# A change to a kernel

A Trainium2 kernel in raw Bass. Each change is traced through the code before it is run; then its result is given, and at the end why.

## The inputs

From the reference program:

~~~python
kernel_name = 'mk_hybrid_d1_jaxref_r4_156df9'
~~~

The reference program's inputs, by name, type and shape:

~~~text
L0_attn_a_x: float32 [2, 2048, 256]
L0_attn_a_Wq: float32 [16, 256, 16]
L0_attn_a_Wk: float32 [16, 256, 16]
L0_attn_a_Wv: float32 [16, 256, 16]
L0_attn_b_in_proj_w: float32 [8, 1024, 256]
L0_attn_b_conv_w: float32 [8, 512, 1, 4]
L0_attn_b_conv_b: float32 [8, 512]
L0_attn_b_out_proj_w: float32 [8, 256, 512]
L0_attn_b_router_w1: float32 [128, 256]
L0_attn_b_router_w2: float32 [8, 128]
L0_ffn_weight: float32 [256, 256]
~~~

## The kernel

This version passes the check below. Parts that the changes do not touch are left out, as marked.

~~~python
from contextlib import ExitStack
import numpy as np
import concourse.bass as bass
from concourse import mybir
F32 = mybir.dt.float32
F32R = mybir.dt.float32r
BF16 = mybir.dt.bfloat16
ALU = mybir.AluOpType
ACT = mybir.ActivationFunctionType
AX = mybir.AxisListType
P = 128
BATCH, SEQ, EMB = 2, 2048, 256
TOK = BATCH * SEQ
TILES = TOK // P
SBLK = TOK // 512
KC = EMB // P
HEADS, DH = 16, 16
# ... lines 18 to 23 left out
EPS = 1e-5
# ... lines 25 to 31 left out
def steps(eng, n):
    yield 0
    with eng.Fori(1, n) as i:
        yield i
def first(i):
    return isinstance(i, int) and i == 0
class Chain:
    def __init__(self, eng, sem, base=0):
        self.eng, self.sem, self.base, self.n = eng, sem, base, 0
    def __call__(self, ins):
# ... lines 42 to 203 stand in the diff
    for kb, (b, q) in enumerate(blocks):
        units = 4 * (q + 1)
        nb, nq = blocks[(kb + 1) % len(blocks)]
        maxes = [("max", nb, nq, qt, pair, ch) for qt in range(4) for pair in range(GRP // 2) for ch in range(nq + 1)]
        slots = GRP * units
        done = 0
        for u in range(units):
            for h in range(GRP):
# ... lines 212 to 224 left out
def phase_attention(nc, env, qk_parts, max_rows):
    with ExitStack() as ctx:
        def sb(name, shape, dt=F32):
            return ctx.enter_context(nc.sbuf_tensor("at_" + name, shape, dt))
        sem = env["sem"]
        ident, identb, mask_q, mask_k = env["ident"], env["identb"], env["mask_q"], env["mask_k"]
        res, v_all = env["res"], env["v_all"]
# ... lines 232 to 259 left out
        o_copied, turned, turn_chain = sem("at_o_copied"), sem("at_turned"), sem("at_turn_chain")
# ... lines 261 to 263 left out
        with nc.Block() as block:
            @block.sync
            def _(sp):
# ... lines 267 to 284 left out
            def _(pool):
                for b in range(BATCH):
                    pool.memset(vb[b][:, :, :, DH:], 1.0).then_inc(v_ones, 1)
                for g in steps(pool, NGRP):
                    for b in range(BATCH):
                        if not first(g):
                            pool.wait_ge(valued, item_end(b, g))
                        for t in range(KTILES):
                            ins = pool.tensor_copy(vb[b][:, t, :, 0:DH], v_all[:, b * KTILES + t, bass.ts(g, GRP), :])
                        ins.then_inc(v_copied[b], 1)
            @block.tensor
            def _(pe):
# ... lines 297 to 323 left out
                with pe.Fori(0, NGRP) as g:
                    s = m = v = n_lift = n_turn = 0
                    for step in order:
# ... lines 327 to 364 left out
                        else:
# ... lines 366 to 369 left out
                            ins.then_inc(turned, 1)
                            n_turn += 1
            @block.scalar
            def _(act):
                with act.Fori(0, NGRP) as g:
                    s = v = n = 0
                    for kind, b, q, u, h in [o for o in order if o[0] in ("score", "value")]:
# ... lines 377 to 385 left out
                        else:
                            v += 1
                            if u == 4 * q + 3:
                                act.wait_ge(valued, g * n_value + v)
                                if n:
                                    act.wait_ge(turned, g * n_block + n)
                                act.activation(o_t[:], ps_o[:], ACT.Copy).then_inc(o_copied, 1)
                                n += 1
            @block.vector
            def _(dve):
                def max_step(step, m, base):
                    _, b, q, qt, pair, ch = step
# ... lines 398 to 401 left out
                def lift(b, q, count, chain_base, max_base):
# ... lines 403 to 408 left out
                    dve.tensor_tensor(nm3[:, :, 2], nm_r[:], nm3[:, :, 1], ALU.subtract).then_inc(nm_ready, 1)
# ... lines 410 to 417 left out
                with dve.Fori(0, NGRP) as g:
                    m = n_lift = n_turn = 0
                    for step in order:
# ... lines 421 to 428 left out
                        elif kind == "turn":
                            dve.wait_ge(turned, g * n_block + n_turn + 1)
# ... lines 431 to 437 left out
                            link(dve.tensor_tensor(r, r, gain[:].rearrange("p t h d -> p t (h d)"), ALU.add))
                            n_turn += 1
def transposed_block(res, s):
    return res[:, bass.ts(s, 4), :].rearrange("p t d -> p (t d)").rearrange("p (c q) -> p c q", c=KC)
def phase_ffn(nc, env, name, w_t, untranspose, out=None):
    with ExitStack() as ctx:
        def sb(n, shape, dt=F32):
            return ctx.enter_context(nc.sbuf_tensor(f"{name}_{n}", shape, dt))
        def ps(n, shape):
# ... lines 447 to 472 stand in the diff
                sp.dma_start(w_raw[:], w_t.rearrange("(c p) n -> p c n", p=P)).then_inc(loaded, 16)
# ... lines 474 to 496 stand in the diff
                link(dve.tensor_scalar(nhalf[:], scale[:], -0.5, None, ALU.mult))
# ... lines 498 to 525 stand in the diff
                    for s in range(SBLK):
                        if s:
                            pe.wait_ge(joined, s)
                        for t in range(4):
                            for c in range(KC):
# ... lines 531 to 556 stand in the diff
            return ctx.enter_context(nc.sbuf_tensor("rt_" + n, shape, dt))
        def ps(n, shape):
            return ctx.enter_context(nc.psum_tensor("rt_" + n, shape, F32))
# ... lines 560 to 572 stand in the diff
        cand = sb("cand", [P, TILES, EXPERTS])
        pick1 = sb("pick1", [P, TILES, EXPERTS])
# ... lines 575 to 592 stand in the diff
                sp.dma_start(w1_raw[:], w1_t.rearrange("(c p) n -> p c n", p=P)).then_inc(loaded, 16)
                sp.dma_start(w2[:], w2_t).then_inc(loaded, 16)
                sp.wait_ge(comb_copied, 1)
                for half in range(2):
                    dst = comb_t[half * 16:(half + 1) * 16].rearrange("a e t -> (a e) t")
                    sp.dma_start(dst, comb_tt[:, half]).then_inc(stored, 16)
                sp.wait_ge(stored, 32)
            @block.gpsimd
# ... lines 601 to 638 stand in the diff
                def pick(out, top):
                    link(dve.tensor_reduce(top[:], lg[:], AX.X, ALU.max))
                    link(dve.tensor_tensor(out[:], lg[:], wide(top), ALU.not_equal))
                    link(dve.scalar_tensor_tensor(out=out[:], in0=out[:], scalar=float(EXPERTS), in1=idx[:],
                                                  op0=ALU.mult, op1=ALU.add))
                    link(dve.tensor_reduce(m2[:], out[:], AX.X, ALU.min))
                    link(dve.tensor_tensor(out[:], out[:], wide(m2), ALU.is_equal))
                link(dve.tensor_copy(lg[:], ps_l[:]))
                link(dve.tensor_reduce(m1[:], lg[:], AX.X, ALU.max))
                dve.tensor_tensor(cand[:], lg[:], wide(m1), ALU.subtract).then_inc(shifted, 1)
                dve.wait_ge(shifted, 1)
                pick(pick1, m1)
                link(dve.scalar_tensor_tensor(out=lg[:], in0=pick1[:], scalar=NEG, in1=lg[:],
                                              op0=ALU.mult, op1=ALU.add))
                pick(pick2, m1)
                link(dve.tensor_tensor(pick1[:], pick1[:], pick2[:], ALU.add))
                dve.wait_ge(exp_done, 1)
                link(dve.tensor_tensor(ex[:], ex[:], pick1[:], ALU.mult))
                link(dve.tensor_reduce(m1[:], ex[:], AX.X, ALU.add))
                link(dve.reciprocal(m2[:], m1[:]))
# ... lines 659 to 707 stand in the diff
            return ctx.enter_context(nc.sbuf_tensor("mx_" + n, shape, dt))
        def ps(n, shape):
            return ctx.enter_context(nc.psum_tensor("mx_" + n, shape, F32))
        def sem(n):
            return env["sem"]("mx_" + n)
        res, ht_hi, ht_lo = env["res"], env["ht_hi"], env["ht_lo"]
        WIN, WOUT = KC * 2 * INNER, CCH * EMB
# ... lines 715 to 717 left out
        w_raw = sb("w_raw", [P, WIN + WOUT])
        w_hi = sb("w_hi", [P, 2, WIN + WOUT], F32R)
        w_lo = sb("w_lo", [P, 2, WIN + WOUT], F32R)
# ... lines 721 to 730 left out
        part = sb("part", [P, KC, 512])
# ... lines 732 to 740 left out
        w_hi_done, w_lo_done, hist_zero = sem("w_hi"), sem("w_lo"), sem("hist_zero")
        x_made, z_made, o_made = sem("x_made"), sem("z_made"), sem("o_made")
        x_copied, gated, silu_done, hi_done = sem("x_copied"), sem("gated"), sem("silu"), sem("hi")
        tap, mul_done, lo_done = sem("tap"), sem("mul"), sem("lo")
        hist_done, weighted, added = sem("hist"), sem("weighted"), sem("added")
# ... lines 746 to 754 left out
        with nc.Block() as block:
            @block.sync
            def _(sp):
                sp.dma_start(cw[:], conv_w).then_inc(c_loaded, 16)
                sp.dma_start(cb[:], conv_b).then_inc(c_loaded, 16)
                sp.dma_start(keep[:], keep_hist).then_inc(c_loaded, 16)
                def load_weights(e):
                    sp.dma_start(w_raw[:, 0:WIN].rearrange("p (c n) -> p c n", c=KC),
                                 win_t[bass.ds(e, 1)].rearrange("a (c p) n -> p (a c) n", p=P)).then_inc(w_loaded, 16)
                    sp.dma_start(w_raw[:, WIN:].rearrange("p (c n) -> p c n", c=CCH),
                                 wout_t[bass.ds(e, 1)].rearrange("a (c p) n -> p (a c) n", p=P)).then_inc(w_loaded, 16)
                def turn(pair, last):
                    for par, e, s, j, n, prev in walk(sp, pair):
                        if isinstance(s, int) and s == 0:
                            sp.wait_ge(w_lo_done, (e + 1) * CCH)
                            load_weights(EXPERTS - 1 if last and par else e + 1)
                        sp.wait_ge(weighted, n + 1)
                        src = comb_t[bass.ds(s * 4, 4), bass.ds(e, 1), :].rearrange("a e t -> e a t")
                        sp.dma_start(comb[:, j].rearrange("p (a t) -> p a t", a=4), src.to_broadcast([P, 4, P]))\
                          .then_inc(comb_loaded[j], 16)
                load_weights(0)
                with sp.Fori(0, EXPERTS // 2 - 1) as pair:
                    turn(pair, False)
                turn(EXPERTS // 2 - 1, True)
            @block.tensor
            def _(pe):
                pe.sem_inc(o_made, ACT_BUFS)
                def gated_in(par, e, s, j, n, c):
# ... lines 783 to 786 left out
                    for out, made, freed, col in ((ps_x, x_made, x_copied, INNER), (ps_z, z_made, gated, 0)):
                        pe.wait_ge(freed, k + 1)
                        i = 0
                        for kc in range(KC):
                            hi, lo = (w_in(w, par, kc, col + c * P) for w in (w_hi, w_lo))
# ... lines 792 to 920 left out
                def low(n, c):
                    k = n * CCH + c
                    pool.wait_ge(hi_done, k + 1)
                    pool.tensor_tensor(act_lo[:, c], act_x[:, c % 2], act_hi[:, c].bitcast(F32), ALU.subtract)\
                        .then_inc(lo_done, 1)
# ... lines 926 to 949 left out
def transformer(nc, x, wq_t, wk_t, wv_t, win_t, conv_w, conv_b, wout_t, w1_t, w2_t, wf_t,
                identity, identity_b, mask_q, mask_k, max_rows, ones, keep_hist, out):
    qk_parts = nc.dram_tensor("qk_parts", [2, 3, EMB, TOK], BF16, kind="Internal").ap()
    comb_t = nc.dram_tensor("comb_t", [TILES, EXPERTS, P], F32, kind="Internal").ap()
    with ExitStack() as ctx:
        def keep(name, shape, dt=F32):
            return ctx.enter_context(nc.sbuf_tensor("sb_" + name, shape, dt))
        env = {"sem": lambda name: ctx.enter_context(nc.semaphore(name))}
        consts = {"ident": (identity, F32, P), "ones": (ones, F32, P), "identb": (identity_b, BF16, P),
                  "mask_q": (mask_q, BF16, P), "mask_k": (mask_k, BF16, P)}
        for name, (_, dt, n) in consts.items():
            env[name] = keep(name, [P, n], dt)
        env["res"] = keep("res", [P, TILES, EMB])
        env["const_loaded"], env["const_dmas"] = env["sem"]("const_loaded"), len(consts)
        with nc.Block() as block:
            @block.sync
            def _(sp):
                for name, (src, _, _) in consts.items():
                    sp.dma_start(env[name][:], src).then_inc(env["const_loaded"], 16)
                sp.wait_ge(env["const_loaded"], len(consts) * 16)
        with ExitStack() as attention:
            env["v_all"] = attention.enter_context(nc.sbuf_tensor("v_all", [P, TILES, HEADS, DH], F32))
# ... lines 972 to 975 left out
            env["ht_hi"] = mixture.enter_context(nc.sbuf_tensor("ht_hi", [P, KC, TOK], F32R))
            env["ht_lo"] = mixture.enter_context(nc.sbuf_tensor("ht_lo", [P, KC, TOK], F32R))
# ... lines 978 to 1013 left out
~~~

## The check

Each version is built for the chip and then run in the instruction-level simulator with its race detector on. The run must end, and the outputs must be finite and agree with the reference within bounds. A version can fail by a data race, a semaphore race, a deadlock, NaN or inf, wrong values, a read of memory that it has not written, or a refusal by the build. The simulator fills memory that was never written with NaN and refuses most reads of bytes that still belong to an earlier tile.

## Change 1, to the kernel above

~~~diff
--- before.py
+++ after.py
@@ -42,162 +42,223 @@
         ins.then_inc(self.sem, 1)
         self.n += 1
         self.eng.wait_ge(self.sem, self.base + self.n)
-def layernorm_stats(dve, x, work, link, var_ready, sqrt_done, k):
-    stats, mean, ve, rstd, tmp = work["stats"], work["mean"], work["ve"], work["rstd"], work["tmp"]
-    with dve.Fori(0, TILES) as i:
-        dve.bn_stats(stats[:, i, :], x[:, i, :]).then_inc(work["stats_sem"], 1)
-    dve.wait_ge(work["stats_sem"], TILES * (k + 1))
-    even, odd = stats[:, :, 1], stats[:, :, 4]
-    link(dve.tensor_tensor(mean[:], even, odd, ALU.add))
-    link(dve.tensor_scalar(mean[:], mean[:], 0.5, None, ALU.mult))
-    link(dve.tensor_tensor(tmp[:], even, odd, ALU.subtract))
-    link(dve.scalar_tensor_tensor(out=tmp[:], in0=tmp[:], scalar=0.25, in1=tmp[:], op0=ALU.mult, op1=ALU.mult))
-    link(dve.tensor_tensor(ve[:], stats[:, :, 2], stats[:, :, 5], ALU.add))
-    link(dve.scalar_tensor_tensor(out=ve[:], in0=ve[:], scalar=1.0 / EMB, in1=tmp[:], op0=ALU.mult, op1=ALU.add))
-    link(dve.tensor_scalar(ve[:], ve[:], EPS, None, ALU.add))
-    dve.tensor_copy(rstd[:], ve[:]).then_inc(var_ready, 1)
-    dve.wait_ge(sqrt_done, k + 1)
-    link(dve.reciprocal(rstd[:], work["root"][:]))
-    link(dve.tensor_tensor(tmp[:], rstd[:], rstd[:], ALU.mult))
-    link(dve.tensor_tensor(tmp[:], tmp[:], ve[:], ALU.mult))
-    link(dve.tensor_scalar(tmp[:], tmp[:], -0.5, 1.5, ALU.mult, ALU.add))
-    link(dve.tensor_tensor(rstd[:], rstd[:], tmp[:], ALU.mult))
-def layernorm_root(act, work, var_ready, sqrt_done, k):
-    act.wait_ge(var_ready, k + 1)
-    act.activation(work["root"][:], work["rstd"][:], ACT.Sqrt).then_inc(sqrt_done, 1)
-def layernorm_buffers(sb, sem, name):
-    w = {"stats": sb(name + "_stats", [P, TILES, 6])}
-    for n in ("mean", "ve", "rstd", "tmp", "root"):
-        w[n] = sb(f"{name}_{n}", [P, TILES])
-    w["stats_sem"] = sem(name + "_stats_sem")
-    return w
+def pipeline(eng, step):
+    with eng.Fori(0, SBLK // 2 - 1) as h:
+        for j in range(2):
+            step(h * 2 + j, j, True, False)
+    step(SBLK - 2, 0, False, False)
+    step(SBLK - 1, 1, False, True)
+class Norm:
+    def __init__(self, env, name, sb, ps, used=None, per=1, outputs=None):
+        sem = env["sem"]
+        self.used, self.per = used, per
+        self.env, self.res, self.outputs = env, env["res"], outputs
+        self.stats = sb("stats", [P, 2, 4, 6])
+        self.mean, self.var, self.tmp = (sb(n, [P, 2, 4]) for n in ("mean", "var", "tmp"))
+        self.rstd, self.root, self.sq, self.scaled = (sb(n, [P, 2, 4]) for n in ("rstd", "root", "sq", "scaled"))
+        self.eps, self.nhalf, self.threehalf, self.power = (sb("n_" + n, [P, 4]) for n in ("eps", "nhalf", "threehalf", "power"))
+        self.xn = sb("xn", [P, 2, 4, EMB])
+        if outputs is None:
+            self.xt_hi = sb("xt_hi", [P, 2, KC, 512], F32R)
+            self.xt_lo = sb("xt_lo", [P, 2, KC, 512], F32R)
+        self.ps_t = ps("ps_t", [P, KC, 512])
+        for n in ("var_chain", "var_ready", "root_chain", "root_done", "normed", "transposed", "high_done",
+                  "low_done", "set"):
+            setattr(self, n + "_s", sem(f"{name}_{n}"))
+    def hi(self, i, j):
+        return self.xt_hi[:, j] if self.outputs is None else self.outputs[0][:, :, bass.ds(i * 512, 512)]
+    def lo(self, i, j):
+        return self.xt_lo[:, j] if self.outputs is None else self.outputs[1][:, :, bass.ds(i * 512, 512)]
+    def constants(self, pool):
+        for buf, value in ((self.eps, EPS), (self.nhalf, -0.5), (self.threehalf, 1.5), (self.power, -0.5)):
+            pool.memset(buf[:], value).then_inc(self.set_s, 1)
+        pool.wait_ge(self.set_s, 4)
+    def root_of(self, pool, i, j):
+        link = Chain(pool, self.root_chain_s, i * 6)
+        y, sq, sc = self.root[:, j], self.sq[:, j], self.scaled[:, j]
+        pool.wait_ge(self.var_ready_s, i + 1)
+        link(pool.tensor_tensor(sc, self.var[:, j], self.eps[:], ALU.add))
+        link(pool.tensor_tensor(y, sc, self.power[:], ALU.pow))
+        link(pool.tensor_tensor(sq, y, y, ALU.mult))
+        link(pool.tensor_tensor(sq, sq, sc, ALU.mult))
+        link(pool.tensor_tensor(sq, sq, self.nhalf[:], ALU.mult))
+        link(pool.tensor_tensor(sq, sq, self.threehalf[:], ALU.add))
+        pool.tensor_tensor(self.rstd[:, j], y, sq, ALU.mult).then_inc(self.root_done_s, 1)
+    def norm(self, dve, i, j):
+        link = Chain(dve, self.var_chain_s, i * 6)
+        st = self.stats[:, j]
+        for t in range(4):
+            ins = dve.bn_stats(st[:, t], self.res[:, i * 4 + t, :])
+        link(ins)
+        even, odd = st[:, :, 1], st[:, :, 4]
+        mean, var, tmp = self.mean[:, j], self.var[:, j], self.tmp[:, j]
+        link(dve.tensor_tensor(mean, even, odd, ALU.add))
+        link(dve.tensor_scalar(mean, mean, 0.5, None, ALU.mult))
+        link(dve.tensor_tensor(tmp, even, odd, ALU.subtract))
+        link(dve.scalar_tensor_tensor(out=tmp, in0=tmp, scalar=0.25, in1=tmp, op0=ALU.mult, op1=ALU.mult))
+        link(dve.tensor_tensor(var, st[:, :, 2], st[:, :, 5], ALU.add))
+        dve.scalar_tensor_tensor(out=var, in0=var, scalar=1.0 / EMB, in1=tmp, op0=ALU.mult, op1=ALU.add)\
+           .then_inc(self.var_ready_s, 1)
+    def apply(self, dve, i, j):
+        dve.wait_ge(self.root_done_s, i + 1)
+        dve.wait_ge(self.transposed_s, i + 1)
+        for t in range(4):
+            ins = dve.tensor_scalar(self.xn[:, j, t], self.res[:, i * 4 + t, :], self.mean[:, j, t:t + 1],
+                                    self.rstd[:, j, t:t + 1], ALU.subtract, ALU.mult)
+        ins.then_inc(self.normed_s, 1)
+    def turn(self, pe, i, j):
+        pe.wait_ge(self.normed_s, i + 1)
+        pe.wait_ge(self.low_done_s, i + 1)
+        for c in range(KC):
+            for t in range(4):
+                ins = pe.transpose(self.ps_t[:, c, t * P:(t + 1) * P], self.xn[:, j, t, c * P:(c + 1) * P],
+                                   self.env["ident"][:])
+        ins.then_inc(self.transposed_s, 1)
+    def high(self, act, i, j):
+        act.wait_ge(self.transposed_s, i + 1 + 2)
+        if self.used is not None:
+            act.wait_ge(self.used, (i + 1) * self.per)
+        act.activation(self.hi(i, j), self.ps_t[:], ACT.Copy).then_inc(self.high_done_s, 1)
+    def low(self, dve, i, j):
+        dve.wait_ge(self.high_done_s, i + 1)
+        dve.tensor_tensor(self.lo(i, j), self.ps_t[:], self.hi(i, j).bitcast(F32), ALU.subtract)\
+           .then_inc(self.low_done_s, 1)
+    def wait_parts(self, pe, i):
+        pe.wait_ge(self.low_done_s, i + 1 + 1)
 def phase_project(nc, env, x, wq_t, wk_t, wv_t, qk_parts):
     with ExitStack() as ctx:
         def sb(name, shape, dt=F32):
             return ctx.enter_context(nc.sbuf_tensor("pj_" + name, shape, dt))
-        sem = env["sem"]
-        ident = env["ident"]
+        def ps(name, shape):
+            return ctx.enter_context(nc.psum_tensor("pj_" + name, shape, F32))
+        def sem(name):
+            return env["sem"]("pj_" + name)
         res, v_all = env["res"], env["v_all"]
-        ln = layernorm_buffers(sb, sem, "ln1")
         w_raw = sb("w_raw", [P, 3, KC, EMB])
         w_hi = sb("w_hi", [P, 3, KC, EMB], F32R)
         w_lo = sb("w_lo", [P, 3, KC, EMB], F32R)
-        xn = sb("xn", [P, 4, EMB])
-        xt_hi = sb("xt_hi", [P, KC, 512], F32R)
-        xt_lo = sb("xt_lo", [P, KC, 512], F32R)
-        part = sb("part", [P, 4, 3, 512], BF16)
+        part = sb("part", [P, 2, 4, 3, 512], BF16)
         rest = sb("rest", [P, 4, 512])
-        ps_t = ctx.enter_context(nc.psum_tensor("pj_ps_t", [P, KC, 512], F32))
-        ps_p = ctx.enter_context(nc.psum_tensor("pj_ps_p", [P, 6, 512], F32))
-        loaded_x, loaded_w, loaded_c = sem("pj_loaded_x"), sem("pj_loaded_w"), env["const_loaded"]
-        var_ready, sqrt_done = sem("pj_var"), sem("pj_sqrt")
-        w_hi_done, w_lo_done = sem("pj_w_hi"), sem("pj_w_lo")
-        normed, transposed = sem("pj_normed"), sem("pj_transposed")
-        hi_done, lo_done, projected = sem("pj_hi"), sem("pj_lo"), sem("pj_projected")
-        first_done, rest_done, mid_done, low_done = sem("pj_first"), sem("pj_rest"), sem("pj_mid"), sem("pj_low")
-        v_done, stored, chain = sem("pj_v_done"), sem("pj_stored"), sem("pj_chain")
+        ps_p = ps("ps_p", [P, 6, 512])
+        loaded_x, loaded_w, loaded_c = sem("loaded_x"), sem("loaded_w"), env["const_loaded"]
+        w_hi_done, w_lo_done = sem("w_hi"), sem("w_lo")
+        projected, first_done, rest_done, mid_done, low_done = (
+            sem("projected"), sem("first"), sem("rest"), sem("mid"), sem("low"))
+        norm = Norm(env, "pj_n", sb, ps, projected, 6)
+        v_done, stored = sem("v_done"), [sem("stored0"), sem("stored1")]
         with nc.Block() as block:
             @block.sync
             def _(sp):
+                for j in range(2):
+                    sp.sem_inc(stored[j], 64)
                 xv = x.rearrange("b (n p) d -> p (b n) d", p=P)
-                sp.dma_start(res[:, 0:TILES // 2, :], xv[:, 0:TILES // 2, :]).then_inc(loaded_x, 16)
-                sp.dma_start(res[:, TILES // 2:, :], xv[:, TILES // 2:, :]).then_inc(loaded_x, 16)
-                for j, w in enumerate((wq_t, wk_t, wv_t)):
-                    sp.dma_start(w_raw[:, j], w.rearrange("(c p) n -> p c n", p=P)).then_inc(loaded_w, 16)
-                for s in steps(sp, SBLK):
+                for s in range(SBLK):
+                    sp.dma_start(res[:, 4 * s:4 * s + 4, :], xv[:, 4 * s:4 * s + 4, :]).then_inc(loaded_x, 16)
+                    if s < 3:
+                        w = (wq_t, wk_t, wv_t)[s]
+                        sp.dma_start(w_raw[:, s], w.rearrange("(c p) n -> p c n", p=P)).then_inc(loaded_w, 16)
+                def step(i, p, more, last):
                     for j in range(4):
-                        sp.wait_ge(first_done, s * 4 + j + 1)
-                        sp.wait_ge(mid_done, s * 4 + j + 1)
-                        sp.wait_ge(low_done, s * 4 + j + 1)
-                        dst = qk_parts[j // 2, :, (j % 2) * P:(j % 2 + 1) * P, bass.ts(s, 512)]
-                        sp.dma_start(dst.rearrange("a p t -> p a t"), part[:, j]).then_inc(stored, 16)
-                sp.wait_ge(stored, SBLK * 4 * 16)
+                        sp.wait_ge(mid_done, i * 4 + j + 1)
+                        sp.wait_ge(low_done, i * 4 + j + 1 + 4)
+                        dst = qk_parts[j // 2, :, (j % 2) * P:(j % 2 + 1) * P, bass.ds(i * 512, 512)]
+                        sp.dma_start(dst.rearrange("a p t -> p a t"), part[:, p, j]).then_inc(stored[p], 16)
+                pipeline(sp, step)
+                for j in range(2):
+                    sp.wait_ge(stored[j], (SBLK // 2 + 1) * 64)
             @block.scalar
             def _(act):
+                act.sem_inc(v_done, 2)
                 act.wait_ge(loaded_w, 48)
                 act.activation(w_hi[:], w_raw[:], ACT.Copy).then_inc(w_hi_done, 1)
-                layernorm_root(act, ln, var_ready, sqrt_done, 0)
-                for s in steps(act, SBLK):
-                    act.wait_ge(transposed, s + 1)
-                    if not first(s):
-                        act.wait_ge(projected, s * 6)
-                    act.activation(xt_hi[:], ps_t[:], ACT.Copy).then_inc(hi_done, 1)
+                norm.high(act, 0, 0)
+                def step(i, p, more, last):
+                    if not last:
+                        norm.high(act, i + 1, 1 - p)
+                    act.wait_ge(stored[p], (i - p) * 32 + 64)
                     for j in range(4):
-                        act.wait_ge(projected, s * 6 + j + 1)
-                        if not first(s):
-                            act.wait_ge(stored, (s * 4) * 16)
-                        act.activation(part[:, j, 0], ps_p[:, j], ACT.Copy).then_inc(first_done, 1)
+                        act.wait_ge(projected, i * 6 + j + 1 + 12)
+                        act.activation(part[:, p, j, 0], ps_p[:, j], ACT.Copy).then_inc(first_done, 1)
+                    for j in range(2):
+                        act.wait_ge(projected, i * 6 + j + 5 + 12)
+                        act.activation(v_all[:, bass.ds(i * 4 + 2 * j, 2), :, :].rearrange("p a h d -> p (a h d)"),
+                                       ps_p[:, 4 + j], ACT.Copy).then_inc(v_done, 1)
                     for j in range(4):
-                        act.wait_ge(rest_done, s * 4 + j + 1)
-                        act.activation(part[:, j, 1], rest[:, j], ACT.Copy).then_inc(mid_done, 1)
-                    for j in range(2):
-                        act.wait_ge(projected, s * 6 + 5 + j)
-                        act.activation(v_all[:, bass.ds(s * 4 + 2 * j, 2), :, :].rearrange("p a h d -> p (a h d)"),
-                                       ps_p[:, 4 + j], ACT.Copy).then_inc(v_done, 1)
+                        act.wait_ge(rest_done, i * 4 + j + 1 + 4)
+                        act.activation(part[:, p, j, 1], rest[:, j], ACT.Copy).then_inc(mid_done, 1)
+                pipeline(act, step)
             @block.gpsimd
             def _(pool):
-                for s in steps(pool, SBLK):
+                pool.sem_inc(low_done, 4)
+                norm.constants(pool)
+                norm.root_of(pool, 0, 0)
+                norm.root_of(pool, 1, 1)
+                def step(i, p, more, last):
+                    if more:
+                        norm.root_of(pool, i + 2, p)
                     for j in range(4):
-                        pool.wait_ge(mid_done, s * 4 + j + 1)
-                        pool.tensor_tensor(part[:, j, 2], rest[:, j], part[:, j, 1], ALU.subtract).then_inc(low_done, 1)
+                        pool.wait_ge(mid_done, i * 4 + j + 1)
+                        pool.tensor_tensor(part[:, p, j, 2], rest[:, j], part[:, p, j, 1], ALU.subtract)\
+                            .then_inc(low_done, 1)
+                pipeline(pool, step)
             @block.vector
             def _(dve):
-                link = Chain(dve, chain)
-                dve.wait_ge(loaded_x, 32)
+                dve.sem_inc(rest_done, 4)
+                for i in range(2):
+                    dve.wait_ge(loaded_x, 16 * (i + 1))
+                    norm.norm(dve, i, i)
+                    norm.apply(dve, i, i)
                 dve.wait_ge(w_hi_done, 1)
                 dve.tensor_tensor(w_lo[:], w_raw[:], w_hi[:].bitcast(F32), ALU.subtract).then_inc(w_lo_done, 1)
-                layernorm_stats(dve, res, ln, link, var_ready, sqrt_done, 0)
-                for s in steps(dve, SBLK):
-                    if not first(s):
-                        dve.wait_ge(transposed, s)
-                    for t in range(4):
-                        i = s * 4 + t
-                        ins = dve.tensor_scalar(xn[:, t], res[:, i, :], ln["mean"][:, bass.ds(i, 1)],
-                                                ln["rstd"][:, bass.ds(i, 1)], ALU.subtract, ALU.mult)
-                    ins.then_inc(normed, 1)
-                    dve.wait_ge(hi_done, s + 1)
-                    dve.tensor_tensor(xt_lo[:], ps_t[:], xt_hi[:].bitcast(F32), ALU.subtract).then_inc(lo_done, 1)
+                norm.low(dve, 0, 0)
+                dve.wait_ge(loaded_x, 16 * SBLK)
+                def step(i, p, more, last):
+                    if not last:
+                        norm.low(dve, i + 1, 1 - p)
+                    if more:
+                        norm.norm(dve, i + 2, p)
                     for j in range(4):
-                        dve.wait_ge(first_done, s * 4 + j + 1)
-                        if not first(s):
-                            dve.wait_ge(low_done, s * 4 - 3 + j)
-                        dve.tensor_tensor(rest[:, j], ps_p[:, j], part[:, j, 0], ALU.subtract).then_inc(rest_done, 1)
+                        dve.wait_ge(first_done, i * 4 + j + 1)
+                        dve.wait_ge(low_done, i * 4 + j + 1)
+                        dve.tensor_tensor(rest[:, j], ps_p[:, j], part[:, p, j, 0], ALU.subtract).then_inc(rest_done, 1)
+                        if j == 0 and more:
+                            norm.apply(dve, i + 2, p)
+                pipeline(dve, step)
             @block.tensor
             def _(pe):
+                pe.sem_inc(norm.transposed_s, 2)
+                pe.sem_inc(norm.low_done_s, 1)
+                pe.sem_inc(projected, 12)
                 pe.wait_ge(loaded_c, env["const_dmas"] * 16)
+                norm.turn(pe, 0, 0)
                 pe.wait_ge(w_lo_done, 1)
-                for s in steps(pe, SBLK):
-                    pe.wait_ge(normed, s + 1)
-                    if not first(s):
-                        pe.wait_ge(lo_done, s)
-                    for c in range(KC):
-                        for t in range(4):
-                            ins = pe.transpose(ps_t[:, c, t * P:(t + 1) * P], xn[:, t, c * P:(c + 1) * P], ident[:])
-                    ins.then_inc(transposed, 1)
-                    pe.wait_ge(lo_done, s + 1)
+                def step(i, p, more, last):
+                    if not last:
+                        norm.turn(pe, i + 1, 1 - p)
+                    norm.wait_parts(pe, i)
+                    hi, lo = norm.xt_hi[:, p], norm.xt_lo[:, p]
                     for j in range(4):
-                        if not first(s):
-                            pe.wait_ge(rest_done, s * 4 - 3 + j)
+                        pe.wait_ge(rest_done, i * 4 + j + 1)
                         n = 0
                         for c in range(KC):
                             cols = slice((j % 2) * P, (j % 2 + 1) * P)
-                            for a, b in ((w_hi, xt_hi), (w_hi, xt_lo), (w_lo, xt_hi)):
+                            for a, b in ((w_hi, hi), (w_hi, lo), (w_lo, hi)):
                                 ins = pe.matmul(ps_p[:, j], a[:, j // 2, c, cols], b[:, c],
                                                 start=(n == 0), stop=(n == 3 * KC - 1))
                                 n += 1
                         ins.then_inc(projected, 1)
                     for j in range(2):
-                        if not first(s):
-                            pe.wait_ge(v_done, s * 2 - 1 + j)
+                        pe.wait_ge(v_done, i * 2 + j + 1)
                         for t in range(2):
                             n = 0
                             tok = slice((2 * j + t) * P, (2 * j + t + 1) * P)
                             for c in range(KC):
-                                for a, b in ((xt_hi, w_hi), (xt_lo, w_hi), (xt_hi, w_lo)):
+                                for a, b in ((hi, w_hi), (lo, w_hi), (hi, w_lo)):
                                     ins = pe.matmul(ps_p[:, 4 + j, t * EMB:(t + 1) * EMB], a[:, c, tok], b[:, 2, c],
                                                     start=(n == 0), stop=(n == 3 * KC - 1))
                                     n += 1
                         ins.then_inc(projected, 1)
+                pipeline(pe, step)
 def attention_order():
     blocks = [(b, q) for b in range(BATCH) for q in range(QBLK)]
     order = []
@@ -447,26 +508,19 @@
             return ctx.enter_context(nc.psum_tensor(f"{name}_{n}", shape, F32))
         def sem(n):
             return env["sem"](f"{name}_{n}")
-        ident, ones = env["ident"], env["ones"]
-        res = env["res"]
-        ln = layernorm_buffers(sb, env["sem"], name + "_ln")
+        ident, ones, res = env["ident"], env["ones"], env["res"]
         w_raw = sb("w_raw", [P, KC, EMB])
         w_tern = sb("w_tern", [P, KC, EMB], F32R)
         below = sb("below", [P, KC, EMB])
         absum = sb("absum", [P, 1])
         scale, half, nhalf = sb("scale", [P, 1]), sb("half", [P, 1]), sb("nhalf", [P, 1])
-        xn = sb("xn", [P, 4, EMB])
-        xt_hi = sb("xt_hi", [P, KC, 512], F32R)
-        xt_lo = sb("xt_lo", [P, KC, 512], F32R)
-        ps_t = ps("ps_t", [P, KC, 512])
         ps_f = ps("ps_f", [P, 4, EMB])
         ps_w = ps("ps_w", [P, 512])
         ps_a = ps("ps_a", [P, 4, EMB])
-        loaded, summed, total = sem("loaded"), sem("summed"), sem("total")
-        tern, var_ready, sqrt_done = sem("tern"), sem("var"), sem("sqrt")
-        normed, transposed, hi_done, lo_done = sem("normed"), sem("transposed"), sem("hi"), sem("lo")
+        loaded, summed, total, tern = sem("loaded"), sem("summed"), sem("total"), sem("tern")
         made, added, chain = sem("made"), sem("added"), sem("chain")
         turned, joined, stored = sem("turned"), sem("joined"), sem("stored")
+        norm = Norm(env, name + "_n", sb, ps, made)
         with nc.Block() as block:
             @block.sync
             def _(sp):
@@ -474,23 +528,41 @@
                 if out is not None:
                     ov = out.rearrange("b (n p) d -> p (b n) d", p=P)
                     with sp.Fori(0, SBLK) as s:
-                        sp.wait_ge(added, s + 1)
+                        sp.wait_ge(added, s + 1 + 1)
                         sp.dma_start(ov[:, bass.ts(s, 4), :], res[:, bass.ts(s, 4), :]).then_inc(stored, 16)
                     sp.wait_ge(stored, SBLK * 16)
             @block.scalar
             def _(act):
-                layernorm_root(act, ln, var_ready, sqrt_done, 0)
-                for s in steps(act, SBLK):
-                    act.wait_ge(transposed, s + 1)
-                    if not first(s):
-                        act.wait_ge(made, s)
-                    act.activation(xt_hi[:], ps_t[:], ACT.Copy).then_inc(hi_done, 1)
+                if untranspose:
+                    for s in range(SBLK):
+                        act.wait_ge(turned, s + 1)
+                        act.activation(res[:, 4 * s:4 * s + 4, :], ps_a[:], ACT.Copy).then_inc(joined, 1)
+                norm.high(act, 0, 0)
+                def step(i, p, more, last):
+                    if not last:
+                        norm.high(act, i + 1, 1 - p)
+                pipeline(act, step)
+            @block.gpsimd
+            def _(pool):
+                norm.constants(pool)
+                norm.root_of(pool, 0, 0)
+                norm.root_of(pool, 1, 1)
+                def step(i, p, more, last):
+                    if more:
+                        norm.root_of(pool, i + 2, p)
+                pipeline(pool, step)
             @block.vector
             def _(dve):
+                dve.sem_inc(added, 1)
                 link = Chain(dve, chain)
                 dve.wait_ge(loaded, 16)
                 link(dve.tensor_reduce(absum[:], w_raw[:], AX.XY, ALU.add, apply_absolute_value=True))
                 dve.tensor_copy(half[:], absum[:]).then_inc(summed, 1)
+                for i in range(2):
+                    if untranspose:
+                        dve.wait_ge(joined, i + 1)
+                    norm.norm(dve, i, i)
+                    norm.apply(dve, i, i)
                 dve.wait_ge(total, 1)
                 link(dve.tensor_scalar(scale[:], ps_w[:, 0:1], 1.0 / (EMB * EMB), EPS, ALU.mult, ALU.max))
                 link(dve.tensor_scalar(half[:], scale[:], 0.5, None, ALU.mult))
@@ -498,28 +570,26 @@
                 link(dve.tensor_scalar(below[:], w_raw[:], nhalf[:, 0:1], None, ALU.is_lt))
                 dve.scalar_tensor_tensor(out=w_tern[:], in0=w_raw[:], scalar=half[:, 0:1], in1=below[:],
                                          op0=ALU.is_gt, op1=ALU.subtract).then_inc(tern, 1)
+                norm.low(dve, 0, 0)
                 if untranspose:
-                    with dve.Fori(0, SBLK) as s:
-                        dve.wait_ge(turned, s + 1)
-                        dve.tensor_copy(res[:, bass.ts(s, 4), :], ps_a[:]).then_inc(joined, 1)
                     dve.wait_ge(joined, SBLK)
-                layernorm_stats(dve, res, ln, link, var_ready, sqrt_done, 0)
-                for s in steps(dve, SBLK):
-                    if not first(s):
-                        dve.wait_ge(transposed, s)
-                    for t in range(4):
-                        i = s * 4 + t
-                        ins = dve.tensor_scalar(xn[:, t], res[:, i, :], ln["mean"][:, bass.ds(i, 1)],
-                                                ln["rstd"][:, bass.ds(i, 1)], ALU.subtract, ALU.mult)
-                    ins.then_inc(normed, 1)
-                    dve.wait_ge(hi_done, s + 1)
-                    dve.tensor_tensor(xt_lo[:], ps_t[:], xt_hi[:].bitcast(F32), ALU.subtract).then_inc(lo_done, 1)
-                    dve.wait_ge(made, s + 1)
-                    r = res[:, bass.ds(s * 4, 4), :]
+                def step(i, p, more, last):
+                    if not last:
+                        norm.low(dve, i + 1, 1 - p)
+                    if more:
+                        norm.norm(dve, i + 2, p)
+                    dve.wait_ge(made, i + 1 + 2)
+                    r = res[:, bass.ds(i * 4, 4), :]
                     dve.scalar_tensor_tensor(out=r, in0=ps_f[:], scalar=scale[:, 0:1], in1=r,
                                              op0=ALU.mult, op1=ALU.add).then_inc(added, 1)
+                    if more:
+                        norm.apply(dve, i + 2, p)
+                pipeline(dve, step)
             @block.tensor
             def _(pe):
+                pe.sem_inc(norm.transposed_s, 2)
+                pe.sem_inc(norm.low_done_s, 1)
+                pe.sem_inc(made, 2)
                 pe.wait_ge(summed, 1)
                 pe.matmul(ps_w[:, 0:1], ones[:], half[:], start=True, stop=True).then_inc(total, 1)
                 if untranspose:
@@ -531,26 +601,22 @@
                                 ins = pe.transpose(ps_a[:, t, c * P:(c + 1) * P],
                                                    transposed_block(res, s)[:, c, t * P:(t + 1) * P], ident[:])
                         ins.then_inc(turned, 1)
+                norm.turn(pe, 0, 0)
                 pe.wait_ge(tern, 1)
-                for s in steps(pe, SBLK):
-                    pe.wait_ge(normed, s + 1)
-                    if not first(s):
-                        pe.wait_ge(lo_done, s)
-                    for c in range(KC):
-                        for t in range(4):
-                            ins = pe.transpose(ps_t[:, c, t * P:(t + 1) * P], xn[:, t, c * P:(c + 1) * P], ident[:])
-                    ins.then_inc(transposed, 1)
-                    pe.wait_ge(lo_done, s + 1)
-                    if not first(s):
-                        pe.wait_ge(added, s)
+                def step(i, p, more, last):
+                    if not last:
+                        norm.turn(pe, i + 1, 1 - p)
+                    norm.wait_parts(pe, i)
+                    pe.wait_ge(added, i + 1)
                     for t in range(4):
                         n = 0
                         for c in range(KC):
-                            for a in (xt_hi, xt_lo):
-                                ins = pe.matmul(ps_f[:, t], a[:, c, t * P:(t + 1) * P], w_tern[:, c],
+                            for a in (norm.xt_hi, norm.xt_lo):
+                                ins = pe.matmul(ps_f[:, t], a[:, p, c, t * P:(t + 1) * P], w_tern[:, c],
                                                 start=(n == 0), stop=(n == 2 * KC - 1))
                                 n += 1
                     ins.then_inc(made, 1)
+                pipeline(pe, step)
 def phase_router(nc, env, w1_t, w2_t, comb_t):
     with ExitStack() as ctx:
         def sb(n, shape, dt=F32):
@@ -560,13 +626,13 @@
         def sem(n):
             return env["sem"]("rt_" + n)
         ident, res, ht_hi, ht_lo = env["ident"], env["res"], env["ht_hi"], env["ht_lo"]
-        ln = layernorm_buffers(sb, env["sem"], "rt_ln")
+        norm = Norm(env, "rt_n", sb, ps, outputs=(ht_hi, ht_lo))
         w1_raw = sb("w1_raw", [P, KC, RH])
         w1_hi = sb("w1_hi", [P, KC, RH], F32R)
         w1_lo = sb("w1_lo", [P, KC, RH], F32R)
         w2 = sb("w2", [P, EXPERTS])
-        xn = sb("xn", [P, 4, EMB])
-        rh = sb("rh", [P, 512])
+        res_cur = sb("res_cur", [P, 2, 4, EMB])
+        rh = sb("rh", [P, 2, 512])
         lg = sb("lg", [P, TILES, EXPERTS])
         ex = sb("ex", [P, TILES, EXPERTS])
         idx = sb("idx", [P, TILES, EXPERTS])
@@ -575,18 +641,16 @@
         pick2 = sb("pick2", [P, TILES, EXPERTS])
         m1, m2 = sb("m1", [P, TILES]), sb("m2", [P, TILES])
         comb_tt = sb("comb_tt", [P, 2, P])
-        ps_t = ps("ps_t", [P, KC, 512])
         ps_r = ps("ps_r", [P, 512])
         ps_l = ps("ps_l", [P, TILES, EXPERTS])
         ps_b = ps("ps_b", [P, KC, 512])
         ps_c = ps("ps_c", [P, 2, P])
         loaded, w1_hi_done, w1_lo_done = sem("loaded"), sem("w1_hi"), sem("w1_lo")
-        var_ready, sqrt_done = sem("var"), sem("sqrt")
-        normed, transposed, hi_done, lo_done = sem("normed"), sem("transposed"), sem("hi"), sem("lo")
         hidden, silu_done, logit = sem("hidden"), sem("silu"), sem("logit")
         shifted, exp_done, comb_done, comb_turned, comb_copied = (
             sem("shifted"), sem("exp"), sem("comb"), sem("comb_turned"), sem("comb_copied"))
-        turned, kept, chain, stored, idx_done = sem("turned"), sem("kept"), sem("chain"), sem("stored"), sem("idx")
+        moved, turned, kept = sem("moved"), sem("turned"), sem("kept")
+        chain, stored, idx_done = sem("chain"), sem("stored"), sem("idx")
         with nc.Block() as block:
             @block.sync
             def _(sp):
@@ -601,38 +665,50 @@
             def _(pool):
                 pool.iota(idx[:], pattern=[[0, TILES], [1, EXPERTS]], base=0, channel_multiplier=0,
                           allow_small_or_imprecise_dtypes=True).then_inc(idx_done, 1)
+                norm.constants(pool)
+                norm.root_of(pool, 0, 0)
+                norm.root_of(pool, 1, 1)
+                def step(i, p, more, last):
+                    if more:
+                        norm.root_of(pool, i + 2, p)
+                    pool.wait_ge(turned, i + 1)
+                    pool.tensor_copy(res_cur[:, p], res[:, bass.ds(i * 4, 4), :]).then_inc(moved, 1)
+                pipeline(pool, step)
             @block.scalar
             def _(act):
+                act.sem_inc(silu_done, 1)
+                act.sem_inc(kept, 1)
                 act.wait_ge(loaded, 32)
                 act.activation(w1_hi[:], w1_raw[:], ACT.Copy).then_inc(w1_hi_done, 1)
-                layernorm_root(act, ln, var_ready, sqrt_done, 0)
-                for s in steps(act, SBLK):
-                    act.wait_ge(transposed, s + 1)
-                    act.activation(ht_hi[:, :, bass.ts(s, 512)], ps_t[:], ACT.Copy).then_inc(hi_done, 1)
-                    act.wait_ge(hidden, s + 1)
-                    if not first(s):
-                        act.wait_ge(logit, s)
-                    act.activation(rh[:], ps_r[:], ACT.Silu).then_inc(silu_done, 1)
+                norm.high(act, 0, 0)
+                def step(i, p, more, last):
+                    if not last:
+                        norm.high(act, i + 1, 1 - p)
+                    act.wait_ge(hidden, i + 1)
+                    act.wait_ge(logit, i + 1)
+                    act.activation(rh[:, p], ps_r[:], ACT.Silu).then_inc(silu_done, 1)
+                    act.wait_ge(turned, i + 1 + 2)
+                    act.activation(transposed_block(res, i), ps_b[:], ACT.Copy).then_inc(kept, 1)
+                pipeline(act, step)
                 act.wait_ge(shifted, 1)
                 act.activation(ex[:], cand[:], ACT.Exp).then_inc(exp_done, 1)
             @block.vector
             def _(dve):
                 link = Chain(dve, chain)
+                for i in range(2):
+                    norm.norm(dve, i, i)
+                    norm.apply(dve, i, i)
                 dve.wait_ge(w1_hi_done, 1)
                 dve.tensor_tensor(w1_lo[:], w1_raw[:], w1_hi[:].bitcast(F32), ALU.subtract).then_inc(w1_lo_done, 1)
-                layernorm_stats(dve, res, ln, link, var_ready, sqrt_done, 0)
-                for s in steps(dve, SBLK):
-                    if not first(s):
-                        dve.wait_ge(transposed, s)
-                    for t in range(4):
-                        i = s * 4 + t
-                        ins = dve.tensor_scalar(xn[:, t], res[:, i, :], ln["mean"][:, bass.ds(i, 1)],
-                                                ln["rstd"][:, bass.ds(i, 1)], ALU.subtract, ALU.mult)
-                    ins.then_inc(normed, 1)
-                    dve.wait_ge(hi_done, s + 1)
-                    dve.tensor_tensor(ht_lo[:, :, bass.ts(s, 512)], ps_t[:], ht_hi[:, :, bass.ts(s, 512)].bitcast(F32),
-                                      ALU.subtract).then_inc(lo_done, 1)
-                dve.wait_ge(logit, SBLK)
+                norm.low(dve, 0, 0)
+                def step(i, p, more, last):
+                    if not last:
+                        norm.low(dve, i + 1, 1 - p)
+                    if more:
+                        norm.norm(dve, i + 2, p)
+                        norm.apply(dve, i + 2, p)
+                pipeline(dve, step)
+                dve.wait_ge(logit, SBLK + 2)
                 dve.wait_ge(idx_done, 1)
                 def wide(a):
                     return a[:].unsqueeze(2).to_broadcast([P, TILES, EXPERTS])
@@ -659,49 +735,44 @@
                 dve.tensor_tensor(ex[:], ex[:], wide(m2), ALU.mult).then_inc(comb_done, 1)
                 dve.wait_ge(comb_turned, 1)
                 dve.tensor_copy(comb_tt[:], ps_c[:]).then_inc(comb_copied, 1)
-                for s in range(SBLK):
-                    dve.wait_ge(turned, s + 1)
-                    dve.tensor_copy(transposed_block(res, s), ps_b[:]).then_inc(kept, 1)
             @block.tensor
             def _(pe):
+                pe.sem_inc(norm.transposed_s, 2)
+                pe.sem_inc(norm.low_done_s, 1)
+                pe.sem_inc(logit, 2)
+                pe.sem_inc(turned, 2)
+                norm.turn(pe, 0, 0)
                 pe.wait_ge(w1_lo_done, 1)
-                for s in steps(pe, SBLK):
-                    pe.wait_ge(normed, s + 1)
-                    if not first(s):
-                        pe.wait_ge(lo_done, s)
-                    for c in range(KC):
-                        for t in range(4):
-                            ins = pe.transpose(ps_t[:, c, t * P:(t + 1) * P], xn[:, t, c * P:(c + 1) * P], ident[:])
-                    ins.then_inc(transposed, 1)
-                    pe.wait_ge(lo_done, s + 1)
-                    if not first(s):
-                        pe.wait_ge(silu_done, s)
+                def step(i, p, more, last):
+                    if not last:
+                        norm.turn(pe, i + 1, 1 - p)
+                    norm.wait_parts(pe, i)
+                    pe.wait_ge(silu_done, i + 1)
                     n = 0
                     for c in range(KC):
                         for a, b in ((w1_hi, ht_hi), (w1_hi, ht_lo), (w1_lo, ht_hi)):
-                            ins = pe.matmul(ps_r[:], a[:, c], b[:, c, bass.ts(s, 512)],
+                            ins = pe.matmul(ps_r[:], a[:, c], b[:, c, bass.ds(i * 512, 512)],
                                             start=(n == 0), stop=(n == 3 * KC - 1))
                             n += 1
                     ins.then_inc(hidden, 1)
-                    pe.wait_ge(silu_done, s + 1)
+                    pe.wait_ge(kept, i + 1)
+                    pe.wait_ge(moved, i + 1)
                     for t in range(4):
-                        ins = pe.matmul(ps_l[:, bass.ds(s * 4 + t, 1), :].rearrange("p a e -> p (a e)"),
-                                        rh[:, t * P:(t + 1) * P], w2[:], start=True, stop=True)
-                    ins.then_inc(logit, 1)
-                for s in range(SBLK):
-                    if s:
-                        pe.wait_ge(kept, s)
-                    for c in range(KC):
-                        for t in range(4):
-                            ins = pe.transpose(ps_b[:, c, t * P:(t + 1) * P], res[:, 4 * s + t, c * P:(c + 1) * P],
+                        for c in range(KC):
+                            ins = pe.transpose(ps_b[:, c, t * P:(t + 1) * P], res_cur[:, p, t, c * P:(c + 1) * P],
                                                ident[:])
                     ins.then_inc(turned, 1)
-                    if s == 0:
-                        pe.wait_ge(comb_done, 1)
-                        for half in range(2):
-                            ins = pe.transpose(ps_c[:, half], ex[:, half * 16:(half + 1) * 16, :]
-                                               .rearrange("p a e -> p (a e)"), ident[:])
-                        ins.then_inc(comb_turned, 1)
+                    pe.wait_ge(silu_done, i + 1 + 1)
+                    for t in range(4):
+                        ins = pe.matmul(ps_l[:, bass.ds(i * 4 + t, 1), :].rearrange("p a e -> p (a e)"),
+                                        rh[:, p, t * P:(t + 1) * P], w2[:], start=True, stop=True)
+                    ins.then_inc(logit, 1)
+                pipeline(pe, step)
+                pe.wait_ge(comb_done, 1)
+                for half in range(2):
+                    ins = pe.transpose(ps_c[:, half], ex[:, half * 16:(half + 1) * 16, :]
+                                       .rearrange("p a e -> p (a e)"), ident[:])
+                ins.then_inc(comb_turned, 1)
 def phase_mixture(nc, env, win_t, conv_w, conv_b, wout_t, comb_t, keep_hist):
     with ExitStack() as ctx:
         def sb(n, shape, dt=F32):
~~~

### Trace

1. Hunks in the diff's order.
- The `layernorm_*` helpers go. `pipeline` (six looped steps in pairs, then 6 and 7) and class `Norm` come: double-buffered `stats`, `mean`, `var`, `rstd`, `xn`, `xt_hi/lo`, one `ps_t` of 2 banks, nine semaphores, root on gpsimd by `ALU.pow`.
- `phase_project`: x arrives in eight DMAs on `loaded_x`, with the weights between them. `part` is doubled, `stored` becomes two semaphores, many semaphores are pre-incremented.
- `phase_ffn`: the untranspose copy moves to scalar, gpsimd gets the roots, `added` and `made` are offset.
- `phase_router`: `res_cur`, doubled `rh`, and the residual transposes move into the main loop.

2. Banks and space. Project PSUM: `ps_t` 2 + `ps_p` 6 = 8 banks, as before. The FFN has 2+2+1+2 = 7. The router's PSUM tensors keep their shapes. Project SBUF: `res` 32 KiB, `v_all` 32, weights 18, `xn` 8, `xt_*` 16, `part` 24, `rest` 8, far below 208 KiB with the constants. The router adds `res_cur` 8 KiB, a second `rh` and a second half of `xn`, beside 64 KiB of `ht_*`. Space is no concern.

3. Operands. `root_of` touches only SBUF, so gpsimd never meets PSUM. `eps`, `power`, `nhalf` and `threehalf` are [P,4] and match `self.var[:, j]`; `constants` writes them and waits `set_s` for 4. The Trainium skill does not say whether gpsimd takes `pow`; nothing printed refuses it.

4. Chain counts. `norm` links bn_stats, two on mean, two on tmp, one on var: 6, matching `i * 6`. `root_of` links six: sc, y and four writes of sq. Also 6. Both bases agree.

5. `ps_t` and `xn` in project. `transposed_s` starts at 2. `apply(i)` waits i+1: i=0 and 1 pass, i=2 needs 3, which is turn 0. `high(i)` waits i+3, so turn i is complete. `low_done_s` starts at 1; `turn(i)` waits i+1, hence low i-1. `wait_parts` waits i+2, hence low i. For i=7 these are 10 and 9, and the totals reach 10 and 9. The reuse is closed.

6. `xt_hi[:, j]`: `used` is `projected`, offset 12. `high(2)` waits 18, meaning step 0's six groups. `low(2)` follows `high(2)`. The scalar engine's reads of `ps_p` wait `i*6+j+1+12`, exactly group j; the v groups wait `i*6+j+5+12`. Good.

7. `ps_p` and `rest`. A matmul on bank j waits `rest_done` i*4+j+1 with offset 4, so step i-1's subtraction is done; the scalar copy precedes that through `first_done`. The v banks wait i*2+j+1 with offset 2. `rest[:, j]` is overwritten after `low_done` i*4+j+1 with offset 4, so gpsimd has finished step i-1, and it had waited for `mid_done`. All closed.

8. Could `stored[p]` be met by the wrong DMAs? It starts at 64. The scalar engine waits `(i - p) * 32 + 64`: i=0 gives 64, i=2 gives 128, i=7 gives 256. At i=2 only step 0's four DMAs have been issued on `stored[0]`, because step 2's need `mid_done` of step 2. The count is everything outstanding, hence exact. The final value 320 = 64+256. A preload beside DMA increments departs from the Trainium skill's DMA rule that the semaphore be 0 at first DMA use; the arithmetic still holds here, and how the simulator treats it is not shown.

9. `loaded_x`. The sync engine issues, without any wait, `sp.dma_start(res[:, 4 * s:4 * s + 4, :], ...).then_inc(loaded_x, 16)` for s = 0..7. Vector does `dve.wait_ge(loaded_x, 16 * (i + 1))` for i=0,1 and then `norm.norm(dve, i, i)`, whose bn_stats reads `res[:, i*4+t]`. Can 16 be reached while chunk 0 is still in flight? The Trainium skill's page "DMA: Bandwidth & Descriptors" states that each transfer's up to 16 SDMA engines post +1 independently, that completion is not FIFO per issuing engine, and that a wait for 16·(k+1) on a semaphore shared by DMAs in flight can pass before DMA k has landed. Example: engines 0–14 post for chunk 0 and engine 0 also posts for chunk 1. The sum is 16, yet engine 15's partitions of chunk 0 are missing.

10. Does something else order it? Before the first wait the vector engine has only `dve.sem_inc(rest_done, 4)`. `const_loaded` belongs to an earlier block. The weight DMAs count on `loaded_w`. No per-chunk semaphore exists, and sync waits for nothing between the issues. The later `dve.wait_ge(loaded_x, 16 * SBLK)` is exact at 128, but it follows norm and apply of blocks 0 and 1. The removed code had `dve.wait_ge(loaded_x, 32)` for two DMAs, the full total. So the waits for 16 and 32 can be met by different increments, and nothing closes this.

11. Project deadlock check. Step 0: vector's `low(1)` needs `high(1)`, which needs `turn(1)`, which needs `low(0)`, issued earlier. `apply(2)` needs `root_done` 3, from gpsimd's first act of step 0 after `norm(2)`. `high(2)` needs all of step 0's matmuls, whose waits are met by the preloads. Steps 6 and 7 drop the i+2 work on every engine. No cycle.

12. Reuse of `mean[:, p]` and `rstd[:, p]` at `norm(i+2)`: vector has passed `low(i+1)`, which follows `turn(i+1)` and so `normed` i+2. `apply(i)` is therefore complete. `var[:, p]` was read before `root_done` i+1. Closed.

13. FFN. Scalar writes `res` after `turned` s+1; the tensor engine waits `joined` s before reusing `ps_a`; vector waits `joined` i+1, both from one in-order producer. `made` offset 2: vector waits i+3, group i. `added` offset 1: the tensor engine waits i+1, and the output DMA waits s+2. Exact.

14. Router. `res_cur[:, p]` is rewritten after `turned` i+1 with offset 2, so turn i-2 is over. Scalar writes the `res` block after `turned` i+3, when gpsimd's copy has been consumed; `apply(i)` ended before `turn(i)`. `ps_b` is guarded by `kept` offset 1, `ps_r` by `silu_done` offset 1, `rh[:, p]` by `logit` offset 2. Vector's final wait is SBLK+2 = 10 = 2+8. The order hidden, silu, turned, kept, logit has no cycle.

15. Weighing. The pipelining arithmetic holds everywhere traced. The fault is `loaded_x`: partial waits on one semaphore with eight DMAs outstanding. It sits in the first phase, before any other new hazard, and does not depend on timing to be ambiguous. The stale read behind it would be a data race, but the ambiguous wait itself comes first. A semaphore race at that wait is the forecast.

Verdict before the run: it fails with a semaphore race (chance of passing: 17 in 100).

### Result

The version failed with a semaphore race.

~~~text
SemaphoreRace: DVE (I-584) waits for semaphore $101 pj_loaded_x >= 16, which can be met by SP (I-75) (incremented it to 16) and also by SP (I-83) (incremented it to 96): on hardware the wait may pass after either.
~~~

## Trying a fix

Step 9 found this: DVE (I-584) waits for `pj_loaded_x` >= 16, and SP's I-75 or I-83, taking it to 16 or 96, can satisfy it. Chunks 0 and 1 each need a semaphore; the remaining six may share one, since its wait is for their full total.

~~~diff
--- before.py
+++ after.py
@@ -141,5 +141,6 @@
         rest = sb("rest", [P, 4, 512])
         ps_p = ps("ps_p", [P, 6, 512])
-        loaded_x, loaded_w, loaded_c = sem("loaded_x"), sem("loaded_w"), env["const_loaded"]
+        loaded_x = [sem("loaded_x0"), sem("loaded_x1"), sem("loaded_x2")]
+        loaded_w, loaded_c = sem("loaded_w"), env["const_loaded"]
         w_hi_done, w_lo_done = sem("w_hi"), sem("w_lo")
         projected, first_done, rest_done, mid_done, low_done = (
@@ -154,5 +155,6 @@
                 xv = x.rearrange("b (n p) d -> p (b n) d", p=P)
                 for s in range(SBLK):
-                    sp.dma_start(res[:, 4 * s:4 * s + 4, :], xv[:, 4 * s:4 * s + 4, :]).then_inc(loaded_x, 16)
+                    sp.dma_start(res[:, 4 * s:4 * s + 4, :], xv[:, 4 * s:4 * s + 4, :])\
+                        .then_inc(loaded_x[min(s, 2)], 16)
                     if s < 3:
                         w = (wq_t, wk_t, wv_t)[s]
@@ -206,5 +208,5 @@
                 dve.sem_inc(rest_done, 4)
                 for i in range(2):
-                    dve.wait_ge(loaded_x, 16 * (i + 1))
+                    dve.wait_ge(loaded_x[i], 16)
                     norm.norm(dve, i, i)
                     norm.apply(dve, i, i)
@@ -212,5 +214,5 @@
                 dve.tensor_tensor(w_lo[:], w_raw[:], w_hi[:].bitcast(F32), ALU.subtract).then_inc(w_lo_done, 1)
                 norm.low(dve, 0, 0)
-                dve.wait_ge(loaded_x, 16 * SBLK)
+                dve.wait_ge(loaded_x[2], 16 * (SBLK - 2))
                 def step(i, p, more, last):
                     if not last:
~~~

The waits for chunks 0 and 1 each count the only DMA on their semaphore, and the third waits for 96, the sum of six DMAs, before any later chunk is read. No DMA beyond the counted ones increments any of the three. The patch adds two semaphores, whose headroom is not printed. A second fault in the new pipeline may have been hidden, since this wait comes early; the other printed counts recount cleanly, so passing is the likelier outcome. Chance of passing: 73 in 100.

The patched version passed the check.

The patched version passed the check, which confirms that the shared semaphore was the fault and that the new pipeline hid no second one the check can see; it was not run on a chip. The patch cures the fault with no added order: chunks 0 and 1 can still be normalised while later chunks load. It gives up no part of the change and costs two more semaphores.

## Why change 1 failed

The deciding rule is on the page "DMA: Bandwidth & Descriptors", as step 9 gives it: with several DMAs in flight on one semaphore, a count below the total of their increments does not show that a given one of them has landed. Before the change, the wait of 32 was the total of the two loads.

The fault could reach a chip: `bn_stats` could read stale partitions of `res`, and the page reports such stale reads on trn2 in one test program. This kernel on a chip: not run.

The trace in hindsight. The forecast was right. Steps 9 and 10 decided it and hold: partial waits on a shared semaphore, and nothing else that orders the loads.

Step 11 says too broadly that the preloads meet the waits of step 0's matmuls. They meet those on `rest_done` and `v_done`, while `norm.wait_parts(pe, 0)` waits for `low_done_s` 2 against a preload of 1, so it needs `low(0)`, which vector issues before its loop. There is still no cycle.

Step 8's doubt about `sp.sem_inc(stored[j], 64)` and step 3's about `ALU.pow` on gpsimd are settled for the build and simulator only, since the patched version keeps both; for a chip they stay open. The offset counts of steps 5 to 8 and 12 to 14 recount correctly. The trace named no second fault, and the run showed none.

To carry over. When one bulk load is split into several DMAs so that compute can start early, check that every wait counts all increments on its semaphore that can have been made or be in flight when it passes. An increment that it does not count is safe only if it is ordered after the wait, or after the increments that the wait counted. Where neither holds, as here, the wait can be raised to the total of all the loads, which gives up the early start, the loads that the wait counts can get a semaphore of their own, or the later loads can be held back.
